# A change to a kernel

A Trainium2 kernel in raw Bass. Each change is traced through the code before it is run; then its result is given, and at the end why.

## The inputs

From the reference program:

~~~python
kernel_name = 'mk_gnn_resnorm_d2_gnn_r16_c14c93'
~~~

The reference program's inputs, by name, type and shape:

~~~text
x: float32 [6250, 16]
src: int32 [200000]
dst: int32 [200000]
edge_attr_16: float32 [200000, 16]
edge_attr_8: float32 [200000, 8]
node_vec1: float32 [6250, 1]
L0_gnn_W_msg_tp: float32 [16, 8, 16]
L0_gnn_W_msg_lin: float32 [16, 16]
L0_gnn_W_upd_tp: float32 [16, 16, 16]
L0_gnn_W_upd_lin: float32 [16, 16]
L1_gnn_W_msg: float32 [16, 256]
L1_gnn_b_msg: float32 [256]
L1_gnn_W_attn: float32 [16, 256]
L1_gnn_b_attn: float32 [256]
~~~

## The kernel

This version passes the check below. Parts that the changes do not touch are left out, as marked.

~~~python
from contextlib import ExitStack
import concourse.bass as bass
from concourse import mybir
F32 = mybir.dt.float32
F16 = mybir.dt.float16
BF16 = mybir.dt.bfloat16
I32 = mybir.dt.int32
ALU = mybir.AluOpType
ACT = mybir.ActivationFunctionType
AX = mybir.AxisListType.X
N = 6250
E = 200000
D = 16
DE = 8
P = 125
CH = E // P
J = 8
NBLK = CH // J
LO = 8
HI = -(-N // LO)
NB = -(-HI // 128)
NG = NB * LO
# ... lines 23 to 31 stand in the diff
TN = N // P
RN = 17
# ... lines 34 to 41 stand in the diff
REST = (N - FULL * 128 * LO) // LO
LAST = N - FULL * 128 * LO - REST * LO
# ... lines 44 to 48 left out
TOTAL_STEP = BLOCK_STEP + TN + 1 + 7
PAY_STEP = TOTAL_STEP + 6
# ... lines 51 to 57 stand in the diff
        def sb(name, shape, dt=F32):
            return ctx.enter_context(nc.sbuf_tensor(name, shape, dt))
        def sem(name):
# ... lines 61 to 67 stand in the diff
        gtab = nc.dram_tensor("gtab", (GP * NT, 4), F32, kind="Internal").ap()
        ident = sb("ident", [128, 128])
        ones = sb("ones", [128, 128])
        iota_i = sb("iota_i", [128, HI + 16], I32)
        iota_hi = sb("iota_hi", [128, HI], F16)
        iota_lo = sb("iota_lo", [128, LO])
        iota_p = sb("iota_p", [128, 3])
# ... lines 75 to 81 left out
        wul = sb("wul", [128, 128])
        w1 = sb("w1", [D + 1, D, 2, D])
        w1p = sb("w1p", [D + 1, 3, 2 * C], BF16)
        w1r = sb("w1r", [D + 1, 2 * C])
# ... lines 86 to 91 stand in the diff
        meta_step = sem("meta_step")
# ... lines 93 to 98 left out
        table_cleared = sem("table_cleared")
# ... lines 100 to 102 left out
        with ExitStack() as st:
            def tsb(name, shape, dt=F32):
                return st.enter_context(nc.sbuf_tensor(name, shape, dt))
# ... lines 106 to 109 left out
            m1 = tsb("m1", [GP, NT, MW], I32)
# ... lines 111 to 116 left out
            iota_n = tsb("iota_n", [128, TN + 1 + NT], I32)
            cnt = tsb("cnt", [P, 2, TN + 1])
            blkf = tsb("blkf", [P, TN + 1])
            blki = tsb("blki", [P, TN + 1], I32)
# ... lines 121 to 127 stand in the diff
            shift = tsb("shift", [128, 128])
            base = tsb("base", [128, 4])
            gt = tsb("gt", [GP, NT, 4])
            fill = tsb("fill", [GP, 4, NT])
# ... lines 132 to 135 left out
            tb = tsb("tb", [GP, NT])
            va = tsb("va", [GP, NT, J], BF16)
# ... lines 138 to 142 left out
            gtab_out = sem("gtab_out")
# ... lines 144 to 149 stand in the diff
            pb = st.enter_context(nc.psum_tensor("pb", [128, 2, 2, CUT], F32))
# ... lines 151 to 154 left out
            def _(sp):
                sp.dma_start(srci[:, :], src.rearrange("(p j) -> p j", p=P)).then_inc(index_in, 16)
                sp.dma_start(dsti[:, :], dst.rearrange("(p j) -> p j", p=P)).then_inc(index_in, 16)
                sp.wait_ge(consts_made, 15)
# ... lines 159 to 165 left out
                sp.dma_start(xa[REST:REST + 1, FULL, 0:LAST, :].rearrange("p l c -> p (l c)"),
                             x[N - LAST:N, :].rearrange("(p l) c -> p (l c)", l=LAST)).then_inc(inputs_in, 16)
# ... lines 168 to 182 left out
                for h in range(2):
                    sp.wait_ge(btab_out[h], 16 * ((NB + 1 - h) // 2))
# ... lines 185 to 190 stand in the diff
                for n in range(3):
                    sp.dma_start(w99[6 * D + n:6 * D + n + 1, :], w1p[D:D + 1, n, :]).then_inc(w99_in, 16)
# ... lines 193 to 204 stand in the diff
                g.memset(tri[:, :], 1.0).then_inc(zero_made, 1)
                g.memset(shift[:, :], 0.0).then_inc(zero_made, 1)
                g.wait_ge(zero_made, 3)
                g.affine_select(out=tri[:, :], in_=tri[:, :], compare_op=ALU.is_gt, fill=0.0, base=0,
                                pattern=[[1, 128]], channel_multiplier=-1).then_inc(consts_made, 1)
                g.affine_select(out=shift[:, :], in_=shift[:, :], compare_op=ALU.not_equal, fill=1.0, base=-1,
                                pattern=[[-1, 128]], channel_multiplier=1).then_inc(consts_made, 1)
                g.affine_select(out=ident[:, :], in_=ident[:, :], compare_op=ALU.not_equal, fill=1.0, base=0,
                                pattern=[[-1, 128]], channel_multiplier=1).then_inc(consts_made, 1)
                g.memset(ones[:, :], 1.0).then_inc(consts_made, 1)
                g.memset(xa[:, :, :, :], 0.0).then_inc(consts_made, 1)
                g.memset(wlin[:, :], 0.0).then_inc(consts_made, 1)
                g.memset(wul[:, :], 0.0).then_inc(consts_made, 1)
                g.memset(w0[:, :], 0.0).then_inc(consts_made, 1)
                g.memset(wu[:, :], 0.0).then_inc(consts_made, 1)
                g.memset(xt[:, :, :], 0.0).then_inc(consts_made, 1)
                g.memset(gt[:, :, :], -1.0).then_inc(consts_made, 1)
                for c in range(SEARCHES):
                    g.wait_ge(g_step, KNOWN_STEP[c] if c < 2 else BLOCK_STEP + (c - 1) * RN)
                    for i in range(RN):
                        n = c * RN + i
                        g.indirect_dma_start(near[:, c % 2, i, :], None, dst.rearrange("(b e) -> b e", e=SBL),
                                             bass.IndirectOffsetOnAxis(ap=blki[:, n:n + 1], axis=0)).then_inc(near_in[c], 16)
                g.wait_ge(g_step, PAY_STEP)
                g.wait_ge(gtab_set, 16)
                for n in range(TN):
                    g.indirect_dma_start(gtab, bass.IndirectOffsetOnAxis(ap=gidx[:, n:n + 1], axis=0), pay[:, n, :], None,
                                         bounds_check=GP * NT - 1, oob_is_err=False).then_inc(gtab_out, 16)
            @block.vector
            def _(v):
# ... lines 235 to 243 left out
                def link(ins):
                    count[0] += 1
                    ins.then_inc(g_step, 1)
                    v.wait_ge(g_step, count[0])
# ... lines 248 to 273 left out
                for n in range(TN + 1):
# ... lines 275 to 277 left out
                    note(v.scalar_tensor_tensor(out=junk[:, n % 2, 0:SBL], in0=near[:, n // RN % 2, n % RN, :], scalar=node[:, n:n + 1],
                                                in1=fone[:, 0:SBL], op0=ALU.is_lt, op1=ALU.mult,
                                                accum_out=cnt[:, 1, n:n + 1]))
# ... lines 281 to 287 stand in the diff
                link(v.tensor_scalar(ngi[:, :], ngi[:, :], 3, None, ALU.logical_shift_right))
                v.memset(junk[:, 0, 0:TN], 0.0)
                link(v.tensor_copy(num, ngi[:, :]))
                link(v.tensor_tensor_scan(run, junk[:, 0, 0:TN], num, 0.0, ALU.add, ALU.add))
# ... lines 292 to 298 left out
                v.tensor_copy(pay[:, :, 2], first[:, 1:])
                link(v.tensor_scalar(pay[:, :, 3], deg, base[0:P, 0:1], None, ALU.add))
                skip = float(GP * NT)
                link(v.tensor_scalar(deg, pay[:, :, 3], -skip, None, ALU.add))
# ... lines 303 to 308 stand in the diff
                v.wait_ge(w_step, 1)
                v.tensor_tensor(w1r[:, :], w1f, w1p[:, 0, :], ALU.subtract).then_inc(w_step, 1)
# ... lines 311 to 313 left out
                v.tensor_tensor(w1r[:, :], w1r[:, :], w1p[:, 1, :], ALU.subtract).then_inc(w_step, 1)
# ... lines 315 to 332 left out
                begin, nd, end, gfirst = (fill[:, i, :] for i in range(4))
                aa, lowest, d1, d2 = (ta[:, i, :] for i in range(4))
                mask = lambda lo, n: m1[:, :, lo:lo + n].bitcast(F32)
# ... lines 336 to 338 left out
                v.tensor_copy(m1[:, :, 0], lowest)
                v.tensor_tensor(d1, aa, lowest, ALU.subtract)
                link(v.tensor_tensor(d2, end, lowest, ALU.subtract))
                slot = iota_lo[:, 0:J].unsqueeze(1).to_broadcast([GP, NT, J])
# ... lines 343 to 365 stand in the diff
            @block.tensor
            def _(pe):
                pe.wait_ge(consts_made, 8)
# ... lines 369 to 371 left out
                pe.wait_ge(consts_made, 15)
# ... lines 373 to 389 left out
                pe.matmul(pg[:, 1, 0:1], tri[0:P, :], ngf[:, 2, TN - 1:TN], start=True, stop=True).then_inc(g_pe, 1)
# ... lines 391 to 397 left out
            def _(act):
                act.wait_ge(index_in, 32)
                act.copy(blk0[:, 3], bj(srci)).then_inc(meta_step, 1)
                act.wait_ge(consts_made, 15)
# ... lines 402 to 411 left out
        with ExitStack() as st:
            def tsb(name, shape, dt=F32):
                return st.enter_context(nc.sbuf_tensor(name, shape, dt))
            mt = tsb("mt", [P, 2, 4, J], I32)
# ... lines 416 to 425 left out
            res = tsb("res", [P, 2, J, D])
            ohl = tsb("ohl", [P, 2, J, LO], BF16)
# ... lines 428 to 435 stand in the diff
            gathered = [sem(f"l0_gathered{h}") for h in range(2)]
# ... lines 437 to 447 left out
            rows_made = sem("rows_made")
# ... lines 449 to 456 left out
            def _(sp):
                def load(k, h):
                    sp.dma_start(mt[:, h, :, :].rearrange("p a j -> p (a j)"),
                                 meta0.rearrange("p b c -> p (b c)")[:, bass.ds(k * 4 * J, 4 * J)]).then_inc(loaded[h], 16)
                    sp.dma_start(e8[:, h, :, :].rearrange("p j c -> p (j c)"),
                                 ea8.rearrange("(p j) c -> p (j c)", p=P)[:, bass.ds(k * J * DE, J * DE)]).then_inc(loaded[h], 16)
                    sp.dma_start(e16[:, h, :, :].rearrange("p j c -> p (j c)"),
                                 ea16.rearrange("(p j) c -> p (j c)", p=P)[:, bass.ds(k * J * D, J * D)]).then_inc(loaded[h], 16)
                def store(k, h):
                    sp.dma_start(etab.rearrange("(p j) c -> p (j c)", p=P)[:, bass.ds(k * J * (D + 1), J * (D + 1))],
                                 joined[:, h, :, :].rearrange("p j c -> p (j c)")).then_inc(join_out[h], 16)
                def next_pair(t):
                    for h in range(2):
                        sp.wait_ge(z_done, 2 * t + h + 1)
                        sp.nop(nofuse=True)
                        sp.wait_ge(hilo_done, 2 * t + h + 1)
                        sp.nop(nofuse=True)
                        sp.wait_ge(join_done, 2 * t + h + 1)
                        sp.nop(nofuse=True)
                        load(2 * t + h + 2, h)
                        store(2 * t + h, h)
# ... lines 478 to 498 stand in the diff
                    g.wait_ge(loaded[h], 48 * (t + 1))
                    if not isinstance(t, int):
                        g.wait_ge(msg_done, k - 1)
                    g.nop(nofuse=True)
# ... lines 503 to 513 stand in the diff
                    for h in range(2):
                        gather(2 * t + h, h, t)
            @block.vector
            def _(v):
                v.memset(zb[:, :], 0.0).then_inc(zeroed, 1)
                v.sem_inc(used, 2)
                def messages(k, h, t):
                    v.wait_ge(gathered[h], 16 * J * (t + 1))
                    z = bg[:, h, :, :].rearrange("p s (j h) -> p s j h", j=DE)
                    v.tensor_tensor(z, z, e8[:, h, :, :].unsqueeze(3).to_broadcast([P, J, DE, D]), ALU.mult).then_inc(z_done, 1)
                    v.wait_ge(z_done, k + 1)
                    v.tensor_copy(hilo[:, h, :, :], mt[:, h, 1:3, :]).then_inc(hilo_done, 1)
                    v.tensor_reduce(msg[:, h, :, :], bg[:, h, :, :].rearrange("p s (j h) -> p s h j", j=DE), AX,
                                    ALU.add).then_inc(msg_done, 1)
                    v.wait_ge(hilo_done, k + 1)
                    v.tensor_tensor(ohl[:, h, :, :], iota_lo[0:P, :].unsqueeze(1).to_broadcast([P, J, LO]),
                                    hilo[:, h, 1, :].unsqueeze(2).to_broadcast([P, J, LO]), ALU.is_equal).then_inc(ohl_done, 1)
                def stationaries(k, h):
                    v.wait_ge(used, k + 1)
                    v.wait_ge(act_done, 2 * k + 2)
                    v.tensor_tensor(res[:, h, :, :], sact[:, h, :, :], s1[:, h, :, :], ALU.subtract).then_inc(res_done, 1)
                    for i in range(J):
                        v.tensor_scalar(ohh[:, h, i, :], iota_hi[0:P, :], hilo[:, h, 0, i:i + 1], None,
                                        ALU.is_equal).then_inc(ohh_done, 1)
                        if i == 0:
                            v.wait_ge(res_done, k + 1)
                            v.tensor_copy(s2[:, h, :, :], res[:, h, :, :]).then_inc(s2_done, 1)
# ... lines 541 to 625 left out
        with ExitStack() as st:
            def tsb(name, shape, dt=F32):
                return st.enter_context(nc.sbuf_tensor(name, shape, dt))
# ... lines 629 to 671 left out
            def _(v):
# ... lines 673 to 698 left out
                base = layer_norm(v, n_step, 2)
                layer_norm_end(v, n_step, base, n_root)
            @block.scalar
            def _(act):
                act.wait_ge(u_done, NG // 2)
                act.activation(us[:, :, :, :], u[:, :, :, :], ACT.Silu, scale=float((D * D) ** -0.5)).then_inc(us_done, 1)
# ... lines 705 to 712 left out
        with ExitStack() as st:
            def tsb(name, shape, dt=F32):
                return st.enter_context(nc.sbuf_tensor(name, shape, dt))
            mt = tsb("mt1", [GP, U, MW], I32)
            edge = tsb("edge", [GP, U, J, D + 1], I32)
            xg = tsb("xg", [GP, 4, J, D])
            res = tsb("res1", [GP, 4, J, D])
            parts = tsb("parts", [GP, 4, J, 128], BF16)
            et = tsb("et", [KS, 2, J, 128], BF16)
            work = tsb("work", [GP, 4, J, D, 2, D])
            state = tsb("state", [GP, U, 3 * C])
            top = tsb("top1", [GP, 7, C])
            gap = tsb("gap", [GP, C])
            corr = tsb("corr", [GP, 4, C])
            carry = tsb("carry", [GP, 2, 2 * C])
            pt = st.enter_context(nc.psum_tensor("pt1", [128, 2, J, 128], BF16))
            pw = st.enter_context(nc.psum_tensor("pw", [128, 4, CUT], F32))
            ps = st.enter_context(nc.psum_tensor("ps", [128, 2, CUT], F32))
# ... lines 731 to 737 stand in the diff
            mid_cut = sem("l1_mid_cut")
# ... lines 739 to 743 left out
            masked = sem("l1_masked")
# ... lines 745 to 752 left out
            st_done = sem("l1_st_done")
# ... lines 754 to 756 left out
            def tile(t, q, off):
                m = q + off
                if isinstance(t, int) and not 0 <= U * t + m < NT:
                    return None
                return U * t + m, m % U, t + m // U
            def channels(t, a=None):
                return t.rearrange("p (i o) -> p i o", i=D) if a is None else t.rearrange("p (i a o) -> p i a o", i=D, a=a)
            def wait(eng, what, value):
                if not isinstance(value, int) or value > 0:
                    eng.wait_ge(what, value)
            def rounds(eng, body, before, after):
                for n in range(-before, U):
                    body(n // U, n % U)
                with eng.Fori(1, NT // U - 1) as t:
                    for q in range(U):
                        body(t, q)
                for n in range(NT - U, NT + after):
                    body(n // U, n % U)
            @block.sync
# ... lines 776 to 801 stand in the diff
                        g.tensor_tensor(res[:, b % 4, :, :], edge[:, b, :, 0:D].bitcast(F32), parts[:, b % 4, :, 0:D],
                                        ALU.subtract).then_inc(rest_cut, 1)
                    if at := tile(t, q, 2):
                        n, b, r = at
                        g.wait_ge(mid_cut, n + 1)
                        g.tensor_tensor(parts[:, b % 4, :, 5 * D:6 * D], res[:, b % 4, :, :], parts[:, b % 4, :, 3 * D:4 * D],
                                        ALU.subtract).then_inc(low_cut, 1)
                    if at := tile(t, q, 2):
                        n, b, r = at
                        g.wait_ge(edge_in[b % 4], 16 * (2 * r + b // 4 + 1))
                        wait(g, w_used, 2 + H * (n - 3) if not isinstance(n, int) or n >= 4 else 0)
                        g.nop(nofuse=True)
                        for i in range(J):
                            g.indirect_dma_start(xg[:, b % 4, i, :], None, x1tab,
                                                 bass.IndirectOffsetOnAxis(ap=edge[:, b, i, D:D + 1], axis=0)).then_inc(x_in[b % 4], 16)
                    if at := tile(t, q, 5):
                        n, b, r = at
                        g.wait_ge(meta_in[b], 16 * (r + 1))
# ... lines 820 to 828 stand in the diff
                def body(t, q):
                    now, ahead = tile(t, q, 0), tile(t, q, 1)
                    if now:
                        n, b, r = now
                        act.wait_ge(gap_done, n + 1)
                        act.activation(corr[:, b % 4, :], gap[:, :], ACT.Exp).then_inc(corr_done, 1)
# ... lines 835 to 838 left out
                    if at := tile(t, q, 2):
                        n, b, r = at
                        act.wait_ge(turned, n + 1)
                        wait(act, w_made, J * (n - 1))
                        act.copy(et[:, b % 2, :, :], pt[0:KS, b % 2, :, :]).then_inc(et_copied, 1)
                    if ahead:
                        n, b, r = ahead
                        for i in range(J):
# ... lines 847 to 853 stand in the diff
                        act.copy(parts[:, b % 4, :, 3 * D:5 * D].rearrange("p j (a c) -> p j a c", a=2),
                                 res[:, b % 4, :, :].unsqueeze(2).to_broadcast([GP, J, 2, D])).then_inc(mid_cut, 1)
                    if at := tile(t, q, 4):
                        n, b, r = at
                        act.wait_ge(edge_in[b % 4], 16 * (2 * r + b // 4 + 1))
                        wait(act, turned, n - 3)
                        act.copy(parts[:, b % 4, :, 0:3 * D].rearrange("p j (a c) -> p j a c", a=3),
                                 edge[:, b, :, 0:D].bitcast(F32).unsqueeze(2).to_broadcast([GP, J, 3, D])).then_inc(high_cut, 1)
                    if at := tile(t, q, -1):
                        n, b, r = at
                        act.wait_ge(summed, n + 1)
                        act.copy(state[:, b, C:3 * C], ps[:, b % 2, :]).then_inc(st_done, 1)
                rounds(act, body, 4, 1)
            @block.tensor
            def _(pe):
                pe.wait_ge(primed, 2)
                def body(t, q):
                    def weigh(at, i):
                        n, b, r = at
                        if i % 2 == 0:
                            wait(pe, w_used, H * n + i // 2 + 1)
# ... lines 875 to 916 left out
            def _(v):
                v.sem_inc(w_used, 2)
                v.wait_ge(primed, 2)
                def word(b, i):
                    return mt[:, b, i:i + 1].bitcast(F32)
                def edges(at, i):
                    n, b, r = at
                    v.wait_ge(w_made, J * n + i + 2)
                    v.tensor_tensor(work[:, b % 4, i:i + 2, :, :, :].rearrange("p j i a o -> p (j i) (a o)"),
                                    pw[:, i % 4:i % 4 + 2, :].rearrange("p j (i c) -> p (j i) c", i=D),
                                    xg[:, b % 4, i:i + 2, :].rearrange("p j i -> p (j i)").unsqueeze(2).to_broadcast([GP, 2 * D, 2 * D]),
                                    ALU.mult).then_inc(w_used, 1)
                def maxima(at):
# ... lines 930 to 932 left out
                    v.wait_ge(masked, J * (n + 1))
                    v.tensor_tensor(out(0, 2), s[:, 0:2], s[:, 4:6], ALU.max)
                    v.tensor_tensor(out(2, 4), s[:, 2:4], s[:, 6:8], ALU.max).then_inc(chain, 1)
                    v.wait_ge(chain, MS * n + 1)
# ... lines 937 to 949 stand in the diff
                            s = work[:, b % 4, i:i + 2, :, 0, :]
                            ins = v.tensor_tensor(s, s, channels(state[:, b, 0:C]).unsqueeze(1).to_broadcast([GP, 2, D, D]),
                                                  ALU.subtract)
                        ins.then_inc(less, 1)
                def products(at, half):
                    n, b, r = at
                    v.wait_ge(exped, 2 * n + half + 1)
                    for i in range(half * H, (half + 1) * H, 2):
                        w = work[:, b % 4, i:i + 2, :, :, :]
                        ins = v.tensor_tensor(w[:, :, :, 1, :], w[:, :, :, 1, :], w[:, :, :, 0, :], ALU.mult)
                    ins.then_inc(p_done, 1)
                def carry_on(at):
                    n, b, r = at
                    v.wait_ge(corr_done, n + 1)
                    wait(v, st_done, n)
                    v.tensor_tensor(channels(carry[:, b % 2, :], 2), channels(state[:, (b - 1) % U, C:3 * C], 2),
                                    channels(corr[:, b % 4, :]).unsqueeze(2).to_broadcast([GP, D, 2, D]),
                                    ALU.mult).then_inc(carried, 1)
                def body(t, q):
# ... lines 969 to 981 left out
        with ExitStack() as st:
            def tsb(name, shape, dt=F32):
                return st.enter_context(nc.sbuf_tensor(name, shape, dt))
            ht = tsb("ht", [GP, 2, 3 * C])
# ... lines 986 to 993 left out
            run = tsb("run", [128, 4, 2 * GP])
# ... lines 995 to 1001 stand in the diff
            cs_made = sem("merge_cs_made")
# ... lines 1003 to 1009 left out
            def part(s, a, f):
                c = slice(f * 128, (f + 1) * 128)
# ... lines 1012 to 1022 stand in the diff
                    for f in range(4):
# ... lines 1024 to 1038 left out
            def _(v):
                for s in range(2):
# ... lines 1041 to 1052 stand in the diff
                v.wait_ge(turned, 1)
# ... lines 1054 to 1065 left out
                v.tensor_scalar(neg[:, :], neg[:, :], -BIG, None, ALU.mult).then_inc(step, 1)
# ... lines 1067 to 1075 left out
                v.tensor_tensor(wgt[:, :, :], cs[:, 0, :, :, :].rearrange("c f p s -> c f (p s)"), top[:, :, :],
                                ALU.subtract).then_inc(step, 1)
                v.wait_ge(step, 20)
                v.tensor_tensor(dec[:, :, 1:], dec[:, :, 1:], top[:, :, 1:], ALU.subtract).then_inc(step, 1)
                v.wait_ge(exped, 2)
                sums = cs[:, 1, :, :, :].rearrange("c f p s -> c f (p s)")
                v.tensor_tensor(sums, sums, wgt[:, :, :], ALU.mult).then_inc(weighed, 1)
# ... lines 1083 to 1091 left out
            def _(act):
                act.wait_ge(step, 21)
                act.activation(dec[:, :, :], dec[:, :, :], ACT.Exp).then_inc(exped, 1)
# ... lines 1095 to 1104 stand in the diff
            def tsb(name, shape, dt=F32):
                return st.enter_context(nc.sbuf_tensor(name, shape, dt))
            tab = tsb("tab", [128, 3, LO * D, 2, D])
            ft = tsb("ft", [128, NB, LO, D])
            row_in = [sem(f"row_in{b}") for b in range(NB)]
# ... lines 1110 to 1127 stand in the diff
                             y[:, 0:FULL, :, :].rearrange("p b l c -> p b (l c)")).then_inc(out_out, 16)
                sp.dma_start(out[nfull:nfull + REST * LO, :].rearrange("(p l) c -> p (l c)", l=LO),
                             y[0:REST, FULL, :, :].rearrange("p l c -> p (l c)")).then_inc(out_out, 16)
                sp.dma_start(out[N - LAST:N, :].rearrange("(p l) c -> p (l c)", l=LAST),
                             y[REST:REST + 1, FULL, 0:LAST, :].rearrange("p l c -> p (l c)")).then_inc(out_out, 16)
                sp.wait_ge(out_out, 48)
# ... lines 1134 to 1155 stand in the diff
                layer_norm_end(v, n_step, base, n_root)
# ... lines 1157 to 1165 stand in the diff
                act.wait_ge(n_step, 7)
# ... lines 1167 to 1187 left out
~~~

## The check

Each version is built for the chip and then run in the instruction-level simulator with its race detector on. The run must end, and the outputs must be finite and agree with the reference within bounds. A version can fail by a data race, a semaphore race, a deadlock, NaN or inf, wrong values, a read of memory that it has not written, or a refusal by the build. The simulator fills memory that was never written with NaN and refuses most reads of bytes that still belong to an earlier tile. The race detector takes semaphore waits and drains, with what follows from them, as order. Queue order serves between TensorE's matmuls and transposes, except in the row-tile case below; on another engine it does not order a compute instruction's write after an earlier compute instruction's read, whatever the distance. It also counts as data races, when nothing orders them, two engines on one PSUM bank and 32-partition quadrant, reads included; two matmuls from different row tiles of one tiling mode into one bank and quadrant; and two Pool instructions in which different Q7 cores both read or both write the same 16 partitions, the cores being counted from each operand's start partition. A wait on an engine's compute instruction covers its earlier compute instructions. Most reads of SBUF or PSUM bytes last written under another tensor's name are refused, padding included.

## Change 1, to the kernel above

~~~diff
--- before.py
+++ after.py
@@ -23,9 +23,6 @@
 NPAD = NB * 128 * LO
 HIP = NB * 128
 C = D * D
-HEAD, TAIL = NPAD, NPAD + 128
-ROWS = NPAD + 256
-SKIP = ROWS
 BIG = 1.0e38
 SMP = 4
 SBL = CH // SMP
@@ -34,8 +31,11 @@
 GP = 128
 NT = 240
 U = 8
-MW = 12
+MW = 10
 KS = 99
+EMPTY, NEUTRAL = GP * NT, GP * NT + 1
+ROWS = GP * NT + 2
+SKIP = ROWS
 assert GP * NT * J >= E + (J - 1) * N and NT % U == 0
 EPS = 1e-5
 FULL = N // (128 * LO)
@@ -51,7 +51,7 @@
 FILL_STEP = PAY_STEP + 5
 OVER_STEP = FILL_STEP + 2
 KEY_STEP = OVER_STEP + 1 + 4 + 3 + 1 + 2 + 2
-GROUP_STEPS = KEY_STEP + 5
+GROUP_STEPS = KEY_STEP + 6
 def gnn(nc, x, src, dst, ea16, ea8, node_vec1, Wmt, Wml, Wut, Wul, Wm, bm, Wa, ba, out):
     ctx = ExitStack()
     with ctx:
@@ -61,7 +61,9 @@
             return ctx.enter_context(nc.semaphore(name))
         btab = nc.dram_tensor("btab", (NPAD, DE * D), F32, kind="Internal").ap()
         x1tab = nc.dram_tensor("x1tab", (NPAD, D), F32, kind="Internal").ap()
-        rtab = nc.dram_tensor("rtab", (ROWS, 3 * C), F32, kind="Internal").ap()
+        smax = nc.dram_tensor("smax", (ROWS, C), F32, kind="Internal").ap()
+        ssum = nc.dram_tensor("ssum", (ROWS, 2 * C), F32, kind="Internal").ap()
+        lasttab = nc.dram_tensor("lasttab", (NPAD,), I32, kind="Internal").ap()
         meta0 = nc.dram_tensor("meta0", (P, NBLK, 4 * J), I32, kind="Internal").ap()
         etab = nc.dram_tensor("etab", (E, D + 1), I32, kind="Internal").ap()
         meta1 = nc.dram_tensor("meta1", (GP, NT, MW), I32, kind="Internal").ap()
@@ -86,6 +88,8 @@
         w99 = sb("w99", [KS, 2 * C], BF16)
         identb = sb("identb", [128, 128], BF16)
         ends = sb("ends", [GP, 8])
+        hrow = sb("hrow", [GP, 1], I32)
+        lasti = sb("lasti", [128, NB, LO], I32)
         consts_made = sem("consts_made")
         inputs_in = sem("inputs_in")
         index_in = sem("index_in")
@@ -121,7 +125,9 @@
             near = tsb("near", [P, 2, RN, SBL], I32)
             first = tsb("first", [P, TN + 1])
             ngi = tsb("ngi", [P, TN], I32)
-            ngf = tsb("ngf", [P, 4, TN])
+            ngf = tsb("ngf", [P, 6, TN])
+            lasto = tsb("lasto", [P, TN], I32)
+            pado = tsb("pado", [(NPAD - N) // 9, 9], I32)
             pay = tsb("pay", [P, TN, 4])
             gidx = tsb("gidx", [P, TN], I32)
             tri = tsb("tri", [128, 128])
@@ -144,6 +150,9 @@
             gtab_in = sem("gtab_in")
             g_pe = sem("group_pe")
             w_step = sem("w_step")
+            last_step = sem("last_step")
+            last_out = sem("last_out")
+            last_in = sem("last_in")
             w99_in = sem("w99_in")
             bst = tsb("bst", [128, 2, LO, DE * D])
             pt = st.enter_context(nc.psum_tensor("pt", [128, 2, CUT], F32))
@@ -185,6 +194,11 @@
                 sp.wait_ge(gtab_out, 16 * TN)
                 sp.dma_start(gt[:, :, :].rearrange("p t c -> p (t c)"),
                              gtab.rearrange("(p t) c -> p (t c)", p=GP)).then_inc(gtab_in, 16)
+                sp.wait_ge(last_step, 7)
+                sp.dma_start(lasttab[0:N].rearrange("(p t) -> p t", p=P), lasto[:, :]).then_inc(last_out, 16)
+                sp.dma_start(lasttab[N:NPAD].rearrange("(p t) -> p t", t=9), pado[:, :]).then_inc(last_out, 16)
+                sp.wait_ge(last_out, 32)
+                sp.dma_start(lasti[:, :, :], lasttab.rearrange("(b p l) -> p b l", p=128, l=LO)).then_inc(last_in, 16)
                 sp.wait_ge(w_step, 5)
                 for n, part in enumerate((0, 1, 2, 0, 1, 0)):
                     sp.dma_start(w99[n * D:(n + 1) * D, :], w1p[0:D, part, :]).then_inc(w99_in, 16)
@@ -193,12 +207,13 @@
                 sp.wait_ge(g_step, GROUP_STEPS)
                 sp.dma_start(meta1, m1[:, :, :]).then_inc(meta_out, 16)
                 sp.wait_ge(meta_out, 32)
+                sp.wait_ge(last_in, 16)
                 sp.wait_ge(w99_in, 16 * 9)
                 sp.wait_ge(inputs_in, 16 * (5 + 2 * LO + 4))
             @block.gpsimd
             def _(g):
                 g.iota(iota_i[:, 0:HI], [[1, HI]], base=0, channel_multiplier=0).then_inc(consts_made, 1)
-                g.iota(iota_i[:, HI:HI + 1], [[1, 1]], base=HEAD, channel_multiplier=1).then_inc(consts_made, 1)
+                g.iota(iota_i[:, HI:HI + 1], [[1, 1]], base=0, channel_multiplier=NT).then_inc(consts_made, 1)
                 g.iota(iota_n[:, 0:TN + 1], [[1, TN + 1]], base=0, channel_multiplier=TN).then_inc(consts_made, 1)
                 g.iota(iota_n[:, TN + 1:], [[1, NT]], base=0, channel_multiplier=NT).then_inc(consts_made, 1)
                 g.memset(ident[:, :], 0.0).then_inc(zero_made, 1)
@@ -281,7 +296,7 @@
                 v.wait_ge(g_step, count[0])
                 link(v.scalar_tensor_tensor(out=first[:, :], in0=blkf[:, :], scalar=float(SBL), in1=cnt[:, 1, :],
                                             op0=ALU.mult, op1=ALU.add))
-                deg, num, run, has = (ngf[:, i, :] for i in range(4))
+                deg, num, run, has, final, lastg = (ngf[:, i, :] for i in range(6))
                 link(v.tensor_tensor(deg, first[:, 1:], first[:, 0:TN], ALU.subtract))
                 link(v.tensor_scalar(deg, deg, float(J - 1), None, ALU.add))
                 link(v.tensor_copy(ngi[:, :], deg))
@@ -303,6 +318,18 @@
                 link(v.tensor_tensor(deg, deg, has, ALU.mult))
                 link(v.tensor_scalar(gidx[:, :], deg, skip, None, ALU.add))
                 assert count[0] == PAY_STEP
+                v.memset(pado[:, :], EMPTY).then_inc(last_step, 1)
+                v.tensor_scalar(final, first[:, 1:], float(E), None, ALU.is_ge).then_inc(last_step, 1)
+                v.tensor_scalar(lastg, run, base[0:P, 0:1], -1.0, ALU.add, ALU.add).then_inc(last_step, 1)
+                v.wait_ge(last_step, 3)
+                v.scalar_tensor_tensor(out=final, in0=final, scalar=float(GP * NT), in1=lastg, op0=ALU.mult,
+                                       op1=ALU.max).then_inc(last_step, 1)
+                v.wait_ge(last_step, 4)
+                v.tensor_scalar(final, final, float(GP * NT - 1), -float(EMPTY), ALU.min, ALU.add).then_inc(last_step, 1)
+                v.wait_ge(last_step, 5)
+                v.tensor_tensor(final, final, has, ALU.mult).then_inc(last_step, 1)
+                v.wait_ge(last_step, 6)
+                v.tensor_scalar(lasto[:, :], final, float(EMPTY), None, ALU.add).then_inc(last_step, 1)
                 w1f = w1[:, :, :, :].rearrange("k i a o -> k (i a o)")
                 v.wait_ge(inputs_in, 16 * (5 + 2 * LO + 4))
                 v.tensor_copy(w1p[:, 0, :], w1f).then_inc(w_step, 1)
@@ -343,23 +370,23 @@
                 v.tensor_tensor(va[:, :, :], slot, d1.unsqueeze(2).to_broadcast([GP, NT, J]), ALU.is_ge)
                 link(v.tensor_tensor(vb[:, :, :], slot, d2.unsqueeze(2).to_broadcast([GP, NT, J]), ALU.is_lt))
                 link(v.tensor_tensor(va[:, :, :], va[:, :, :], vb[:, :, :], ALU.mult))
-                v.tensor_scalar(mask(3, J), va[:, :, :], 3 * BIG, -3 * BIG, ALU.mult, ALU.add)
+                v.tensor_scalar(mask(2, J), va[:, :, :], 3 * BIG, -3 * BIG, ALU.mult, ALU.add)
                 v.memset(tb[:, 0:1], 1.0)
                 link(v.tensor_tensor(tb[:, 1:NT], nd[:, 1:NT], nd[:, 0:NT - 1], ALU.not_equal))
-                v.tensor_scalar(mask(2, 1)[:, :, 0], tb[:, :], -BIG, None, ALU.mult)
+                v.tensor_scalar(mask(1, 1)[:, :, 0], tb[:, :], -BIG, None, ALU.mult)
                 v.tensor_copy(ends[:, 0:1], nd[:, 0:1])
                 v.tensor_copy(ends[:, 1:2], nd[:, NT - 1:NT])
                 v.tensor_scalar(ends[:, 4:5], nd[:, 0:1], 1.0, None, ALU.add)
-                v.tensor_scalar(ends[:, 3:4], nd[:, 0:1], -1.0, iota_p[:, 0:1], ALU.mult, ALU.add)
-                v.tensor_scalar(iota_p[:, 1:2], iota_p[:, 0:1], 128.0, None, ALU.add)
                 link(v.tensor_scalar(d1, nd, nd[:, 0:1], None, ALU.is_equal))
                 assert count[0] == KEY_STEP
-                link(v.scalar_tensor_tensor(out=d1, in0=d1, scalar=ends[:, 3:4], in1=nd, op0=ALU.mult, op1=ALU.add))
-                link(v.tensor_scalar(d1, d1, -float(SKIP), None, ALU.add))
-                v.tensor_tensor(d2[:, 0:NT - 1], d1[:, 0:NT - 1], tb[:, 1:NT], ALU.mult)
-                link(v.tensor_scalar(d2[:, NT - 1:NT], iota_p[:, 1:2], -float(SKIP), None, ALU.add))
-                v.memset(m1[:, :, MW - 1], 0)
-                link(v.tensor_scalar(m1[:, :, 1], d2, float(SKIP), None, ALU.add))
+                v.tensor_tensor(ends[:, 6:7], ends[:, 0:1], ends[:, 1:2], ALU.is_equal)
+                link(v.tensor_reduce(ends[:, 3:4], d1, AX, ALU.add))
+                link(v.tensor_scalar(ends[:, 3:4], ends[:, 3:4], iota_p[:, 0:1], -1.0, ALU.add, ALU.add))
+                v.tensor_scalar(ends[:, 5:6], ends[:, 3:4], -1.0, float(NEUTRAL), ALU.mult, ALU.add)
+                link(v.tensor_scalar(iota_p[:, 1:2], iota_p[:, 0:1], float(NT - 1), None, ALU.add))
+                link(v.scalar_tensor_tensor(out=ends[:, 5:6], in0=ends[:, 5:6], scalar=ends[:, 6:7], in1=ends[:, 3:4],
+                                            op0=ALU.mult, op1=ALU.add))
+                link(v.tensor_copy(hrow[:, :], ends[:, 5:6]))
                 v.wait_ge(g_pe, 5)
                 link(v.tensor_scalar(ends[:, 2:3], pg[:, 0, 0:1], -1.0, None, ALU.add))
                 assert count[0] == GROUP_STEPS, count[0]
@@ -428,8 +455,7 @@
             stt = tsb("stt", [P, 2, 3, J, LO, D], BF16)
             ohh = tsb("ohh", [P, 2, J, HI], BF16)
             zb = tsb("zb", [P, CUT], BF16)
-            zrow = tsb("zrow", [128, 3 * C])
-            hrow = tsb("hrow", [128, 3 * C])
+            fixed = tsb("fixed", [1, 2, 3 * C])
             ohx = tsb("ohx", [P, 2, J, LO, D], BF16)
             pagg = st.enter_context(nc.psum_tensor("pagg", [128, 2, CUT], F32))
             loaded = [sem(f"l0_loaded{h}") for h in range(2)]
@@ -478,21 +504,17 @@
                 load(0, 0)
                 load(1, 1)
                 sp.wait_ge(rows_made, 4)
-                sp.dma_start(rtab[HEAD:HEAD + 128, :], hrow[:, :]).then_inc(table_cleared, 16)
-                sp.dma_start(rtab[TAIL:TAIL + 128, :], hrow[:, :]).then_inc(table_cleared, 16)
-                per = NPAD // 128
-                view = rtab[0:NPAD, :].rearrange("(p r) c -> p (r c)", p=128)
-                with sp.Fori(0, per) as t:
-                    next_pair(t)
-                    sp.dma_start(view[:, bass.ds(t * 3 * C, 3 * C)], zrow[:, :]).then_inc(table_cleared, 16)
-                with sp.Fori(per, NBLK // 2 - 1) as t:
+                for r in range(2):
+                    sp.dma_start(smax[EMPTY + r:EMPTY + r + 1, :], fixed[:, r, 0:C]).then_inc(table_cleared, 16)
+                    sp.dma_start(ssum[EMPTY + r:EMPTY + r + 1, :], fixed[:, r, C:3 * C]).then_inc(table_cleared, 16)
+                with sp.Fori(0, NBLK // 2 - 1) as t:
                     next_pair(t)
                 for h in range(2):
                     sp.wait_ge(join_done, NBLK - 1 + h)
                     store(NBLK - 2 + h, h)
                 for h in range(2):
                     sp.wait_ge(join_out[h], 16 * (NBLK // 2 + 1))
-                sp.wait_ge(table_cleared, 16 * (per + 2))
+                sp.wait_ge(table_cleared, 64)
             @block.gpsimd
             def _(g):
                 def gather(k, h, t):
@@ -503,11 +525,11 @@
                     for i in range(J):
                         g.indirect_dma_start(bg[:, h, i, :], None, btab,
                                              bass.IndirectOffsetOnAxis(ap=mt[:, h, 0, i:i + 1], axis=0)).then_inc(gathered[h], 16)
-                g.memset(zrow[:, :], 0.0).then_inc(rows_made, 1)
+                g.memset(fixed[:, :, :], 0.0).then_inc(rows_made, 1)
                 g.wait_ge(rows_made, 1)
-                g.memset(zrow[:, C:3 * C].rearrange("p (i a o) -> p i a o", i=D, a=2)[:, :, 0, :], 1.0).then_inc(rows_made, 1)
-                g.memset(hrow[:, 0:C], -BIG).then_inc(rows_made, 1)
-                g.memset(hrow[:, C:3 * C], 0.0).then_inc(rows_made, 1)
+                g.memset(fixed[:, 0, C:3 * C].rearrange("p (i a o) -> p i a o", i=D, a=2)[:, :, 0, :], 1.0).then_inc(rows_made, 1)
+                g.memset(fixed[:, 1, 0:C], -BIG).then_inc(rows_made, 1)
+                g.memset(fixed[:, 0, 0:C], 0.0).then_inc(rows_made, 1)
                 gather(0, 0, 0)
                 gather(1, 1, 0)
                 with g.Fori(1, NBLK // 2) as t:
@@ -731,7 +753,7 @@
             meta_in = [sem(f"l1_meta_in{q}") for q in range(U)]
             edge_in = [sem(f"l1_edge_in{q}") for q in range(4)]
             x_in = [sem(f"l1_x_in{q}") for q in range(4)]
-            scattered = [sem(f"l1_scattered{q}") for q in range(U)]
+            stored = [sem(f"l1_stored{q}") for q in range(U)]
             primed = sem("l1_primed")
             high_cut = sem("l1_high_cut")
             rest_cut = sem("l1_rest_cut")
@@ -776,26 +798,29 @@
             def _(sp):
                 def load(n, q):
                     sp.dma_start(mt[:, q, :], meta1.rearrange("p t c -> p (t c)")[:, bass.ds(n * MW, MW)]).then_inc(meta_in[q], 16)
+                def store(n, q):
+                    sp.wait_ge(st_done, n + 1)
+                    sp.nop(nofuse=True)
+                    sp.dma_start(ssum[0:GP * NT, :].rearrange("(p t) c -> p (t c)", p=GP)[:, bass.ds(n * 2 * C, 2 * C)],
+                                 state[:, q, C:3 * C]).then_inc(stored[q], 16)
+                    sp.dma_start(smax[0:GP * NT, :].rearrange("(p t) c -> p (t c)", p=GP)[:, bass.ds(n * C, C)],
+                                 state[:, q, 0:C]).then_inc(stored[q], 16)
                 for q in range(U):
                     load(q, q)
                 with sp.Fori(0, NT // U - 1) as t:
                     for q in range(U):
-                        sp.wait_ge(scattered[q], 16 * (t + 1))
-                        sp.nop(nofuse=True)
+                        store(U * t + q, q)
                         load(U * t + q + U, q)
+                for q in range(U):
+                    store(NT - U + q, q)
+                for q in range(U):
+                    sp.wait_ge(stored[q], 32 * (NT // U))
             @block.gpsimd
             def _(g):
                 g.memset(state[:, U - 1, :], 0.0).then_inc(primed, 1)
                 g.memset(parts[:, :, :, :], 1.0).then_inc(primed, 1)
                 g.wait_ge(primed, 2)
                 def body(t, q):
-                    if at := tile(t, q, -2):
-                        n, b, r = at
-                        g.wait_ge(st_done, n + 1)
-                        g.nop(nofuse=True)
-                        g.indirect_dma_start(rtab, bass.IndirectOffsetOnAxis(ap=mt[:, b, 1:2], axis=0),
-                                             state[:, b, :], None,
-                                             bounds_check=ROWS - 1, oob_is_err=False).then_inc(scattered[b], 16)
                     if at := tile(t, q, 3):
                         n, b, r = at
                         g.wait_ge(high_cut, n + 1)
@@ -820,9 +845,7 @@
                         g.nop(nofuse=True)
                         g.indirect_dma_start(edge[:, b, :, :].rearrange("p j c -> p (j c)"), None, etab,
                                              bass.IndirectOffsetOnAxis(ap=mt[:, b, 0:1], axis=0)).then_inc(edge_in[b % 4], 16)
-                rounds(g, body, 5, 2)
-                for q in range(U):
-                    g.wait_ge(scattered[q], 16 * (NT // U))
+                rounds(g, body, 5, 0)
             @block.scalar
             def _(act):
                 act.wait_ge(primed, 2)
@@ -847,7 +870,7 @@
                             if i % 2 == 0:
                                 act.wait_ge(w_used, 2 + H * n + i // 2 + 1)
                             s = work[:, b % 4, i, :, 0, :]
-                            act.activation(s, s, ACT.Identity, bias=mt[:, b, 3 + i:4 + i].bitcast(F32)).then_inc(masked, 1)
+                            act.activation(s, s, ACT.Identity, bias=mt[:, b, 2 + i:3 + i].bitcast(F32)).then_inc(masked, 1)
                     if at := tile(t, q, 3):
                         n, b, r = at
                         act.wait_ge(rest_cut, n + 1)
@@ -937,13 +960,13 @@
                     v.tensor_tensor(top[:, 4:6, :], top[:, 0:2, :], top[:, 2:4, :], ALU.max).then_inc(chain, 1)
                     v.wait_ge(chain, MS * n + 2)
                     v.tensor_tensor(top[:, 6, :], top[:, 4, :], top[:, 5, :], ALU.max).then_inc(chain, 1)
-                    wait(v, scattered[b], 16 * r)
+                    wait(v, stored[b], 32 * r)
                     v.wait_ge(chain, MS * n + 3)
-                    v.scalar_tensor_tensor(out=state[:, b, 0:C], in0=state[:, (b - 1) % U, 0:C], scalar=word(b, 2),
+                    v.scalar_tensor_tensor(out=state[:, b, 0:C], in0=state[:, (b - 1) % U, 0:C], scalar=word(b, 1),
                                            in1=top[:, 6, :], op0=ALU.add, op1=ALU.max).then_inc(chain, 1)
                     v.wait_ge(chain, MS * n + 4)
                     wait(v, corr_done, n)
-                    v.scalar_tensor_tensor(out=gap[:, :], in0=state[:, (b - 1) % U, 0:C], scalar=word(b, 2),
+                    v.scalar_tensor_tensor(out=gap[:, :], in0=state[:, (b - 1) % U, 0:C], scalar=word(b, 1),
                                            in1=state[:, b, 0:C], op0=ALU.add, op1=ALU.subtract).then_inc(gap_done, 1)
                     for half in range(2):
                         for i in range(half * H, (half + 1) * H, 2):
@@ -995,7 +1018,8 @@
             rows = tsb("rows", [GP, 2], I32)
             rowf = tsb("rowf", [GP, 4])
             pm = st.enter_context(nc.psum_tensor("pm", [128, 5, 4, 128], F32))
-            ht_in = sem("ht_in")
+            tail_in = sem("merge_tail_in")
+            head_in = sem("merge_head_in")
             turned = sem("merge_turned")
             m_beside = sem("merge_m_beside")
             LAST_STEP = 22
@@ -1012,11 +1036,12 @@
                 return both[:, s, c] if a == 0 else ht[:, s, C:3 * C][:, c]
             @block.sync
             def _(sp):
-                sp.dma_start(ht[:, 0, :], rtab[HEAD:HEAD + GP, :]).then_inc(ht_in, 16)
-                sp.dma_start(ht[:, 1, :], rtab[TAIL:TAIL + GP, :]).then_inc(ht_in, 16)
+                sp.dma_start(ht[:, 1, 0:C], smax[0:GP * NT, :].rearrange("(p t) c -> p t c", t=NT)[:, NT - 1, :]).then_inc(tail_in, 16)
+                sp.dma_start(ht[:, 1, C:3 * C], ssum[0:GP * NT, :].rearrange("(p t) c -> p t c", t=NT)[:, NT - 1, :]).then_inc(tail_in, 16)
             @block.tensor
             def _(pe):
-                pe.wait_ge(ht_in, 32)
+                pe.wait_ge(tail_in, 32)
+                pe.wait_ge(head_in, 32)
                 pe.wait_ge(m_beside, 2)
                 n = 0
                 for a in range(2):
@@ -1041,12 +1066,14 @@
                     v.tensor_scalar(kd[:, s, :], ident[0:GP, 0:GP], ends[:, s:s + 1], None, ALU.mult).then_inc(step, 1)
                 v.tensor_tensor(rowf[:, 0:1], ends[:, 0:1], ends[:, 1:2], ALU.not_equal).then_inc(step, 1)
                 v.tensor_tensor(rowf[:, 1:2], ends[:, 1:2], ends[:, 2:3], ALU.not_equal).then_inc(step, 1)
-                v.tensor_scalar(rowf[:, 2:4], ends[:, 0:2], -float(SKIP), None, ALU.add).then_inc(step, 1)
+                v.tensor_scalar(rowf[:, 2:3], ends[:, 3:4], -float(SKIP), None, ALU.add)
+                v.tensor_scalar(rowf[:, 3:4], iota_p[:, 1:2], -float(SKIP), None, ALU.add).then_inc(step, 1)
                 v.wait_ge(step, 5)
                 v.tensor_tensor(rowf[:, 0:2], rowf[:, 0:2], rowf[:, 2:4], ALU.mult).then_inc(step, 1)
                 v.wait_ge(step, 6)
                 v.tensor_scalar(rows[:, :], rowf[:, 0:2], float(SKIP), None, ALU.add).then_inc(step, 1)
-                v.wait_ge(ht_in, 32)
+                v.wait_ge(tail_in, 32)
+                v.wait_ge(head_in, 32)
                 for s in range(2):
                     v.tensor_copy(both[:, s, :].rearrange("p (i a o) -> p i a o", i=D, a=2),
                                   ht[:, s, 0:C].rearrange("p (i o) -> p i o", i=D).unsqueeze(2).to_broadcast([GP, D, 2, D])).then_inc(m_beside, 1)
@@ -1095,10 +1122,13 @@
                 act.activation(wgt[:, :, :], wgt[:, :, :], ACT.Exp).then_inc(exped, 1)
             @block.gpsimd
             def _(g):
+                at = bass.IndirectOffsetOnAxis(ap=hrow[:, 0:1], axis=0)
+                g.indirect_dma_start(ht[:, 0, 0:C], None, smax, at).then_inc(head_in, 16)
+                g.indirect_dma_start(ht[:, 0, C:3 * C], None, ssum, at).then_inc(head_in, 16)
                 g.wait_ge(ht_made, 2)
                 for s in range(2):
-                    g.indirect_dma_start(rtab, bass.IndirectOffsetOnAxis(ap=rows[:, s:s + 1], axis=0),
-                                         ht[:, s, :], None,
+                    g.indirect_dma_start(ssum, bass.IndirectOffsetOnAxis(ap=rows[:, s:s + 1], axis=0),
+                                         ht[:, s, C:3 * C], None,
                                          bounds_check=ROWS - 1, oob_is_err=False).then_inc(merged, 16)
                 g.wait_ge(merged, 32)
         with ExitStack() as st:
@@ -1110,18 +1140,12 @@
             inv = tsb("inv", [128, 2, LO * D, D])
             logged = sem("logged")
             guessed = sem("guessed")
-            off_by = sem("off_by")
             f_step = sem("f_step")
             n_step = sem("l1_norm_step")
             n_root = sem("l1_norm_root")
             block = st.enter_context(nc.Block())
-            view = rtab[0:NPAD, :].rearrange("(b p l) c -> b p l c", p=128, l=LO)
             @block.sync
             def _(sp):
-                for b in range(NB):
-                    if b >= 3:
-                        sp.wait_ge(f_step, 3 * (b - 2))
-                    sp.dma_start(tab[:, b % 3, :, :, :].rearrange("p (l i) a o -> p l (i a o)", l=LO), view[b, :, :, C:3 * C]).then_inc(row_in[b], 16)
                 sp.wait_ge(n_step, 9)
                 nfull = FULL * 128 * LO
                 sp.dma_start(out[0:nfull, :].rearrange("(b p l) c -> p b (l c)", p=128, l=LO),
@@ -1134,22 +1158,25 @@
             @block.gpsimd
             def _(g):
                 for b in range(NB):
-                    s = tab[:, b % 3, :, 0, :]
-                    g.wait_ge(guessed, b + 1)
-                    g.tensor_tensor(s, s, inv[:, b % 2, :, :], ALU.mult).then_inc(off_by, 1)
+                    if b >= 3:
+                        g.wait_ge(f_step, 4 * (b - 2))
+                    for l in range(LO):
+                        g.indirect_dma_start(tab[:, b % 3, l * D:(l + 1) * D, :, :].rearrange("p i a o -> p (i a o)"), None,
+                                             ssum,
+                                             bass.IndirectOffsetOnAxis(ap=lasti[:, b, l:l + 1], axis=0)).then_inc(row_in[b], 16)
             @block.vector
             def _(v):
                 for b in range(NB):
                     s, t = tab[:, b % 3, :, 0, :], tab[:, b % 3, :, 1, :]
-                    v.wait_ge(row_in[b], 16)
+                    v.wait_ge(row_in[b], 16 * LO)
                     v.wait_ge(guessed, b + 1)
                     v.tensor_tensor(t, t, inv[:, b % 2, :, :], ALU.mult).then_inc(f_step, 1)
-                    v.wait_ge(off_by, b + 1)
-                    v.wait_ge(f_step, 3 * b + 1)
+                    v.tensor_tensor(s, s, inv[:, b % 2, :, :], ALU.mult).then_inc(f_step, 1)
+                    v.wait_ge(f_step, 4 * b + 2)
                     v.scalar_tensor_tensor(out=t, in0=s, scalar=-2.0, in1=t, op0=ALU.add, op1=ALU.mult).then_inc(f_step, 1)
-                    v.wait_ge(f_step, 3 * b + 2)
+                    v.wait_ge(f_step, 4 * b + 3)
                     v.tensor_reduce(ft[:, b, :, :], t.rearrange("p (l i) o -> p l o i", i=D), AX, ALU.add).then_inc(f_step, 1)
-                v.wait_ge(f_step, 3 * NB)
+                v.wait_ge(f_step, 4 * NB)
                 v.tensor_tensor(y[:, :, :, :], y[:, :, :, :], ft[:, :, :, :], ALU.subtract).then_inc(n_step, 1)
                 v.wait_ge(n_step, 1)
                 base = layer_norm(v, n_step, 1)
@@ -1157,9 +1184,9 @@
             @block.scalar
             def _(act):
                 for b in range(NB):
-                    act.wait_ge(row_in[b], 16)
+                    act.wait_ge(row_in[b], 16 * LO)
                     if b >= 2:
-                        act.wait_ge(f_step, 3 * (b - 2) + 2)
+                        act.wait_ge(f_step, 4 * (b - 2) + 3)
                     act.activation(inv[:, b % 2, :, :], tab[:, b % 3, :, 0, :], ACT.Ln).then_inc(logged, 1)
                     act.wait_ge(logged, b + 1)
                     act.activation(inv[:, b % 2, :, :], inv[:, b % 2, :, :], ACT.Exp, scale=-1.0).then_inc(guessed, 1)
~~~

### Trace

1. Hunks in order.
- Constants: HEAD and TAIL go; MW 12→10, EMPTY = 30720, NEUTRAL = 30721, ROWS = SKIP = 30722, GROUP_STEPS = KEY_STEP + 6.
- DRAM: rtab becomes smax (C wide), ssum (2C wide) and lasttab (7168).
- SBUF: persistent hrow [128,1] and lasti [128,7,8]; ngf gets 6 planes; lasto, pado; semaphores last_step, last_out, last_in.
- Group stage: SP writes lasttab and reloads it as lasti; the iota becomes NT·p; a seven-step vector chain; masks move down a word; the ends algebra changes.
- Layer 0: `fixed` [1,2,768] replaces zrow/hrow; four row DMAs.
- Layer 1: SP stores of state by position replace the Pool scatters; the after-count of `rounds(g, ...)` drops from 2 to 0.
- Merge: tail loads, head gathers, scatters into ssum.
- Final: Pool gathers through lasti; f_step counts 4 per block.

2. Do the counts and shapes hold? HI = 782, NB = 7, NPAD = 7168, and 7168 − 6250 = 918 = 102·9, so pado is [102,9]. Links after KEY_STEP: reduce, ends[3], iota_p[1], the scalar_tensor_tensor, hrow, ends[2]: six, matching the assert. The instructions removed before KEY_STEP were not links. m1 words: 0 lowest, 1 keep mask, 2..9 edge masks; all ten are written, and the readers use `word(b, 1)` and `2 + i`.

3. last_step chain. memset, is_ge and lastg give 1, 2, 3; the wait for 3 precedes the first read of final and lastg. Then 4, 5, 6 are each waited for, and lasto gives 7. SP waits for 7. `run` is the inclusive scan of the groups per node and base the row's prefix, so run + base − 1 is a node's last group. For the last nonempty node first[n+1] = E, so max gives 30720 and min 30719: the padding groups carry that node on. An empty node has has = 0 and yields EMPTY. All values are exact in fp32.

4. lasttab round trip. Both writes increment last_out; SP waits for 32 before the load and for last_in 16 before the block ends. Rows 0..6249 come from lasto (125×50), the rest from pado, so every word is written. Can SP block? gtab_out depends on PAY_STEP, reached before the chain; the gtab_in load is issued earlier, and the vector chain waits on nothing of SP's. No cycle.

5. Head row. d1 is 1 where nd equals nd[0]; its sum + NT·p − 1 is the last group of the first node. With ends[0] = ends[1], ends[6] = 1 and the result is NEUTRAL; otherwise the row itself. ends[6] and ends[5] are written without a link, but the next link's wait follows each of them and covers earlier vector instructions. The copy of the iota into iota_p[0] is left out; the printed old use, HEAD + p, shows the column carries that iota.

6. Layer 0. rows_made reaches 4 after the four memsets, all starting on partition 0, so the Pool core is the same each time. Row EMPTY gets max 0, sums 1 and products 0; row NEUTRAL gets −BIG and zeros. SP waits for 4, then issues four DMAs = 64, the final wait. The loop still makes 99 trips.

7. Layer 1 stores. Trip t = 0, q = 0: st_done ≥ 1, two DMAs of state slot 0 to column block 0, stored[0] = 32, then load of tile 8. Does st_done cover state[:, q, 0:C]? Act waits for summed, the sums need the weighted products, and the vector engine makes these after its maximum. A middle trip, tile 80: the vector engine waits stored[0] ≥ 32·10 before writing slot 0; act's write of C:3C follows through summed. The last: tiles 232..239 are stored after the loop and SP waits for 32·30. Each stored wait asks for the full total of both DMAs, and the next pair is issued only after a vector instruction past that wait, so no partial count is met.

8. load(n+8) used to follow the scatter. Are all readers of mt slot q done by st_done(n)? The edge gather is waited for through edge_in; the mask bias gives masked; word(b,1) is read before gap_done, from which corr_done, carried work and the sums follow. The scatter's index read is gone.

9. The removed Pool wait on st_done also held Pool back. What did it protect?
- edge slot b, tile n over n−8: meta_in for n comes from a load issued after st_done(n−8). Closed.
- res and parts, n over n−4: act's `wait(act, turned, n - 3)` precedes high_cut(n), which Pool waits for; turned(n−4) needs the low cut transposed. The PE wait itself is left out.
- xg: w_used covers tile n−4's edges.
- edge_in[b%4]: step m issues tile m+5, while step m−1 already waited for tile m+1. No mixed count.
The remaining Pool offsets are 2, 3 and 5, so after = 0 reaches tile 239. No wait was added on Pool, and meta(m+5) needs only tile m−3, so no cycle appears.

10. Vector writing state[b,0:C] for tile n after its own reads for tile n−7 needs a semaphore, as order on that engine does not suffice. The chain, gap_done → corr_done and less/exped waits of the intervening tiles supply it.

11. Merge. Tail rows p·NT + 239 fill ht[:,1,:]; the head gathers fill ht[:,0,:], 32 + 32, both waited for by PE and the vector engine. Indices are at most 30721 < 30722. rowf[2] has no increment, but rowf[3]'s brings step to 5 and covers it. rows skips with 30722, above bounds_check 30721. Head and tail rows of a partition differ because the head is used only where ends[0] ≠ ends[1]. The scatters follow ht_made, hence the reads of ssum. The mapping matches lasttab: the first node of p, if it ends inside p, uses p's head row, one ending at the partition's edge its tail row.

12. Final stage. Eight gathers fill tab[b%3] completely: row_in = 128 = 16·LO. For b = 3 Pool waits f_step 4, the whole of block 0. Block b gives 4b+1..4b+4; the waits at 4b+2 and 4b+3 order s, t and the reduce. Act at b = 2 waits for 3, past both readers of inv[0]; the vector engine writes s only after guessed, past act's Ln. (s·inv − 2)·t·inv is −t/s with the Newton correction, and y minus ft adds it. Node 1024b + 8p + l agrees with lasti. merged was waited for before this block.

13. Space: 228 persistent bytes more, less 64 in layer 1 and 1920 in m1; `fixed` equals the two old rows. Nothing notable.

14. No fault follows from the printed lines. The riskiest new access is the early reload of mt and edge once Pool's st_done wait is gone; SP's `sp.wait_ge(st_done, n + 1)` before the load closes it. The forecast is a pass, with residual doubt in the left-out lines around iota_p and the PE waits.

Verdict before the run: it passes the check (chance of passing: 77 in 100).

### Result

The version passed the check. It also gave the right result on a Trainium2 chip.

## Why change 1 passed

A near version deadlocked:

~~~text
DeadlockException: Deadlock detected!
simulate(): machine quiescent with 34 timeline(s) still parked — deadlock:
  core 0 I-1948: parked on SemWait { wait: SyncWait { sync_type: semaphore, id: 204, ant_name: Some("l1_st_done"), wait_mode: sem_ge_reg, wait_value: None, wait_reg: Some("SP_tmp_1945") }, receive_overhead_ns: 0 }
  core 0 I-2190: parked on SemWait { wait: SyncWait { sync_type: semaphore, id: 189, ant_name: Some("l1_mid_cut"), wait_mode: sem_ge_imm, wait_value: Some(1), wait_reg: None }, receive_overhead_ns: 35 }
[cut]
~~~

From that version to this one (the hunks that bear on the fault; 4 others are left out):

~~~diff
--- before.py
+++ after.py
@@ -822,4 +822,9 @@
                 g.wait_ge(primed, 2)
                 def body(t, q):
+                    if at := tile(t, q, 3):
+                        n, b, r = at
+                        g.wait_ge(high_cut, n + 1)
+                        g.tensor_tensor(res[:, b % 4, :, :], edge[:, b, :, 0:D].bitcast(F32), parts[:, b % 4, :, 0:D],
+                                        ALU.subtract).then_inc(rest_cut, 1)
                     if at := tile(t, q, 2):
                         n, b, r = at
~~~

The place it could most easily have broken is Pool's layer-1 `body`, where the change removes the `tile(t, q, -2)` scatter directly above the `tile(t, q, 3)` block. That second block must stay. Its `g.tensor_tensor(res[:, b % 4, :, :], ...)` ends with `.then_inc(rest_cut, 1)`, the only printed increment of `rest_cut`.

The scalar engine waits for `rest_cut` at `n + 1` before the copy that increments `mid_cut`, and Pool's offset-2 block then runs `g.wait_ge(mid_cut, n + 1)`.

The near version lacks the offset-3 block. `rest_cut` then stays 0, the scalar engine cannot reach its first `mid_cut` increment, and Pool stops at tile 0. The message fits: I-2190 is parked on `l1_mid_cut` with the immediate 1, likely Pool's wait for n = 0. I-1948 is parked on `l1_st_done` with the register `SP_tmp_1945`, which fits `sp.wait_ge(st_done, n + 1)` in the SP loop: no tile finishes.

The rule comes from the code: a wait needs an increment that can still be reached. With the block kept, `rest_cut` is produced after `high_cut`, and the version ran through in the simulator and gave the right result on the chip. The near version on a chip: not run.

The trace in hindsight. Step 9 decided it: it lists "The remaining Pool offsets are 2, 3 and 5", so the `rest_cut` producer survives the deletion. It did not follow `rest_cut` to `mid_cut` and back to Pool, the chain that the near version broke; step 14 named the `mt` and `edge` reload as riskiest instead. Recounted: six links after KEY_STEP, 918 = 102·9, 99 trips, `stored` 320 before tile 80 and 960 at the end, 228 bytes, all hold. Steps 3, 5, 9 and 10 rested partly on left-out lines (the group fill, the copy into `iota_p`, the PE wait, parts of the vector body). The pass settles those doubts for the simulator; the correct chip result supports the values there.

To carry over. When a block is removed from an engine's loop body, check that each semaphore the neighbouring blocks increment still has its producer, and follow one prologue tile through the cross-engine chain (here `high_cut`, `rest_cut`, `mid_cut`).
